# A change to a kernel

A Trainium2 kernel in raw Bass. Each change is traced through the code before it is run; then its result is given, and at the end why.

## The inputs

From the reference program:

~~~python
kernel_name = 'mk_gnn_preln_d2_gnn_r32_62fa8a'
~~~

The reference program's inputs, by name, type and shape:

~~~text
x: float32 [1250, 128]
src: int32 [20000]
dst: int32 [20000]
edge_attr_4: float32 [20000, 4]
L0_gnn_W: float32 [128, 128]
L0_gnn_b_W: float32 [128]
L0_gnn_a_src: float32 [128]
L0_gnn_a_dst: float32 [128]
L0_gnn_a_b: float32 [1]
L0_gnn_res_W: float32 [128, 128]
L0_gnn_res_b: float32 [128]
L0_gnn_Wi: float32 [384, 128]
L0_gnn_Wh_g: float32 [384, 128]
L0_gnn_bi: float32 [384]
L0_gnn_bh: float32 [384]
L1_gnn_W_edge: float32 [4, 128, 128]
L1_gnn_b_edge: float32 [4, 128]
L1_gnn_W_ih: float32 [384, 128]
L1_gnn_W_hh: float32 [384, 128]
L1_gnn_b_ih: float32 [384]
L1_gnn_b_hh: float32 [384]
~~~

## The kernel

This version passes the check below. Parts that the changes do not touch are left out, as marked.

~~~python
from contextlib import ExitStack
from collections import namedtuple
import numpy as np
import concourse.bass as bass
from concourse import mybir
ALU = mybir.AluOpType
ACT = mybir.ActivationFunctionType
AX = mybir.AxisListType
F32 = mybir.dt.float32
F16 = mybir.dt.float16
BF16 = mybir.dt.bfloat16
F8 = mybir.dt.float8e4
I32 = mybir.dt.int32
U16 = mybir.dt.uint16
P = 128
N = 1250
E = 20000
TYPES = 4
STEPS = 4
NT = -(-N // P)
NP = NT * P
LAST = N - (NT - 1) * P
ET = -(-E // P)
EFULL = E // P
EREST = E - EFULL * P
GROUP = 4
RING = 2 * GROUP
SLOW = 5
LANE_PART = 20
WIN = 64
SUB = WIN // 2
NW = NP // WIN
NS = NP // SUB
ETP = -(-ET // GROUP) * GROUP
assert ETP % LANE_PART == 0 and ETP % SLOW == 0
SLOTS = NW * ETP
CELLS = NT * WIN
HALF = CELLS // 2
CH = 256
NCH = NP // CH
BASE = 16
ROOM = 22627.0
UNIT = 512.0
LOW_NIBBLES = 0x0F0F
READY = 8
NG = (NCH + 1) // 2
SLOPE = 0.2
CEIL = 1e30
EPS = 1e-5
FAR = 1e30
LOWEST = -1e20
PAD_DST = 1 << 13
W_GAT, W_RES, W_GI, W_GH, W_IH, W_HH, W_EDGE, NWT = 0, 1, 2, 5, 8, 11, 14, 18
B_W, A_SRC, A_DST, B_RES, B_GI, B_GH, B_IH, B_HH, B_EDGE, NB = 0, 1, 2, 3, 4, 7, 10, 13, 16, 20
def build(nc, x, src, dst, attr, W, b_W, a_src, a_dst, a_b, res_W, res_b, Wi, Wh_g, bi, bh,
          W_edge, b_edge, W_ih, W_hh, b_ih, b_hh, out):
    with ExitStack() as ctx:
        def sb(name, shape, dt):
            return ctx.enter_context(nc.sbuf_tensor(name, shape, dt))
        def ps(name, shape, dt=F32):
            return ctx.enter_context(nc.psum_tensor(name, shape, dt))
        def sem(name):
            return ctx.enter_context(nc.semaphore(name))
        def sems(tag, names):
            return namedtuple("Semaphores", names)(*(sem(tag + n) for n in names.split()))
# ... lines 66 to 68 left out
        iota = sb("iota", [P, CELLS], F16)
# ... lines 70 to 82 left out
        def carve(shape, dt, size):
            lo, n = used[0], size * int(np.prod(shape))
            used[0] += n
            assert used[0] <= 2 * ETP * P
            v = store[:, lo // 2:(lo + n) // 2]
            if dt != BF16:
                v = v.bitcast(dt)
            names = "abcd"[:len(shape)]
            return v.rearrange(f"p ({' '.join(names)}) -> p {' '.join(names)}",
                               **dict(zip(names[1:], shape[1:]))) if len(shape) > 1 else v
# ... lines 93 to 117 left out
        half_hot = cell_hot[:].rearrange("p u c -> p (u c)")[:, 0:RING * HALF].rearrange("p (u c) -> p u c", u=RING)
# ... lines 119 to 123 left out
        count_sum = sb("count_sum", [P, NT], F32)
        excess = sb("excess", [P, NT * P], BF16)
# ... lines 126 to 136 left out
        absent = sb("absent", [P, NT * P], F32)
# ... lines 138 to 155 left out
        hn = sb("hn", [P, NT, P], F32)
        hT = sb("hT", [P, NP], F32)
        probT = sb("probT", [P, NP], F32)
# ... lines 159 to 163 left out
        Wh = sb("Wh", [P, NT, P + 1], F32)
        attn = sb("attn", [P, NT, P], F32)
        biasT = probT
        h1 = sb("h1", [P, NP], F32)
        edge_rows = sb("edge_rows", [P, TYPES * P], F32)
        edge_sq = sb("edge_sq", [P, TYPES], F32)
        edge_b = sb("edge_b", [P, TYPES], F32)
        edge_q = sb("edge_q", [P, 4], F32)
# ... lines 172 to 174 left out
        spread = attn[:, TYPES:2 * TYPES]
# ... lines 176 to 194 left out
        bcol = sb("bcol", [P, NB], F32)
        gb = sb("gb", [P, 2, 4], F32)
        x1 = wn[:, 0:NT]
        big = ps("big", [P, 4, 512])
        small = ps("small", [P, 4, 512])
        psA, psB, psC, psD = (small[:, q] for q in range(4))
        smallf = small[:].rearrange("p b c -> p (b c)")
        bigf = big[:].rearrange("p b c -> p (b c)")
        L = sems("ld_", "attr src dst x w0 w1 w2 w3 w4 w5 w6 bias ab out")
        C = sems("c_", "iota pads const ident ident16 free lane_no")
        S0 = sems("s0_", "chain lane_rows lanes_T lanes16 rows ranks ranks_T best best_T table fields_T fields b_diag "
                  "w_T w_sb bias_sb hn stats var rstd norm lanes "
                  "h_T h_sb b_cols proj_ps proj folded Wh_ps Wh s_ps s_rows s_flat s_dst s_lift")
        E1 = sems("e_", "sq link bound gates scale bias wide w_T w_sb spread rows_ps rows")
        K = sems("k_", "cellw taken pair slot window evac digits countT absent counted excess rowmax logit "
                 "lmax shift bent exps probs probT probsb agg denom recip attn")
        G = sems("g_", "a_ps aS gates rz z uu vv n dd ee h turn")
        T = sems("t_", "ps full hi lo")
        X = sems("x_", "ps sum stats mv var rstd norm hn hT_ps hT")
        F = sems("f_", "ps out")
        V = sems("v_", "total total_ps verdict general")
        Z = sems("z_", "start weights cells slot pair window counts sums kept biased zero nodes nodes_sb taken")
        block = ctx.enter_context(nc.Block())
        def fwin(f):
            return f.rearrange("p (i d) -> p i d", i=NT)
        def there(n):
            return not isinstance(n, int) or 0 <= n < NT
        def later(n, k=1):
            return not isinstance(n, int) or n >= k
        def edge_tiles(eng, j, ahead):
            word = eng.value_load(table[0:1, j:j + 1], min_val=0, max_val=65536 * (ETP + 1))
            first, second, tiles = eng.snap(word & 255), eng.snap((word >> 8) & 255), eng.snap(word >> 16)
            total = eng.alloc_register()
            eng.reg_mov(total, ahead + 2 * tiles)
            return (first, second, tiles, ahead), eng.snap(total, min_val=0, max_val=4 * NS * ETP)
        def sub_tile(first, k):
            return nc.s_assert_within(first + k, 0, ETP - GROUP, skip_runtime_bounds_check_because=
                                      "first is a tile of edges, and the groups from it on end within ETP")
        def slow_tile(s, J, t):
            return NT + (s * NT + J) * TYPES + t
        def slow_edges(n, half, k, u):
            return (n * 2 + half) * ETP + k * SLOW + u
        def cell_banks(layer, k):
            pair = k % 2 if layer == 1 else (0, 0, 1, 0, 1)[k]
            return ((big[:, 2], big[:, 3]), (psB, psC))[pair]
        def width(layer, c):
            return min(CH, N - c * CH) if layer == 1 else CH
        def gather_bank(s, c):
            return (psD, psA)[(NG * s + c // 2) % 2][:, c % 2 * CH:c % 2 * CH + width(1, c)]
        def nodes_bank(c):
            return big[:, c, 0:CH] if c < 2 else psA[:, 0:CH]
# ... lines 246 to 274 left out
        def _(pool):
# ... lines 276 to 292 left out
            def norm_scale():
                pool.wait_ge(S0.var, 1)
                g.tensor_tensor(rstd[:], var_e[:], power[:], ALU.pow).then_inc(S0.rstd, 1)
            pool.wait_ge(C.const, 5)
            norm_scale()
            pool.wait_ge(S0.bias_sb, 1)
            pool.wait_ge(E1.sq, 1)
            be = bcol[:, B_EDGE:B_EDGE + TYPES]
            g.tensor_tensor(edge_b[:], be, be, ALU.mult)
            g.tensor_scalar(edge_sq[:], edge_sq[:], 256.0, None, ALU.mult).then_inc(E1.link, 1)
            pool.wait_ge(E1.link, 1)
            g.tensor_tensor(edge_sq[:], edge_sq[:], edge_b[:], ALU.add).then_inc(E1.link, 1)
            pool.wait_ge(E1.link, 2)
            g.tensor_tensor(edge_q[:, 0:2], edge_sq[:, 0:2], edge_sq[:, 2:4], ALU.add).then_inc(E1.link, 1)
            pool.wait_ge(E1.link, 3)
            g.tensor_tensor(edge_q[:, 2:3], edge_q[:, 0:1], edge_q[:, 1:2], ALU.add).then_inc(E1.link, 1)
            pool.wait_ge(E1.link, 4)
            g.tensor_scalar(edge_q[:, 2:3], edge_q[:, 2:3], 1e-30, None, ALU.add).then_inc(E1.link, 1)
            pool.wait_ge(E1.link, 5)
            g.tensor_tensor(edge_q[:, 3:4], edge_q[:, 2:3], power[:, 0:1], ALU.pow).then_inc(E1.bound, 1)
            for l, (gi, gh) in enumerate(((B_GI, B_GH), (B_IH, B_HH))):
                g.tensor_tensor(gb[:, l, 0:2], bcol[:, gi:gi + 2], bcol[:, gh:gh + 2], ALU.add).then_inc(E1.gates, 1)
                g.tensor_scalar(gb[:, l, 2:3], bcol[:, gi + 2:gi + 3], 1.0, None, ALU.mult).then_inc(E1.gates, 1)
                g.tensor_scalar(gb[:, l, 3:4], bcol[:, gh + 2:gh + 3], 0.5, None, ALU.mult).then_inc(E1.gates, 1)
            pool.wait_ge(E1.gates, 6)
            g.tensor_scalar(gb[:, :, 0:2], gb[:, :, 0:2], 0.5, None, ALU.mult).then_inc(E1.gates, 1)
            pool.wait_ge(E1.scale, 1)
            g.tensor_tensor(edge_b[:], be, edge_up[:, 0:1].to_broadcast([P, TYPES]), ALU.mult).then_inc(E1.bias, 1)
            def chunk_scale(y, c):
                i = slice(2 * c, 2 * c + 2)
                pool.wait_ge(X.var, y + 1)
                g.tensor_tensor(rstd[:, i], var_e[:, i], power[:, i], ALU.pow).then_inc(X.rstd, 1)
            def slow_cells(n, J):
                pool.wait_ge(Z.window, 2 * n + 1)
                for half in range(2):
                    last = g.tensor_tensor(cell_w[:, half], fields[:, 2],
                                           base_w[:, bass.ds(2 * J + half, 1)].to_broadcast([P, ETP]), ALU.subtract)
                last.then_inc(Z.cells, 1)
            for c in range(NCH):
                chunk_scale(c, c)
            pool.wait_ge(V.general, 1)
            flag = pool.value_load(general[0:1, 0:1], min_val=0, max_val=1)
            with pool.If(flag):
# ... lines 336 to 344 left out
        def _(act):
# ... lines 346 to 366 left out
            def layernorm_relu(tiles):
                for i in tiles:
                    last = a.activation(hn[:, i], xn[:, i], ACT.Relu, bias=nmr[:, i:i + 1],
                                        scale=rstd[:, i:i + 1])
                return last
            def evac(J, half):
                act.wait_ge(K.window, 2 * J + half + 1)
                if J > 0:
                    act.wait_ge(K.digits, J)
                o = packed.rearrange("p (i d) -> p i d", i=NT)[:, :, half * WIN:(half + 1) * WIN]
                a.copy(o.rearrange("p i (b d) -> p b i d", b=2),
                       big[:, 2 * half:2 * half + 2, 0:HALF].rearrange("p b (i d) -> p b i d", d=SUB)
                       ).then_inc(K.evac, 1)
            def absences(n):
                act.wait_ge(K.countT, n + 1)
                if later(n):
                    act.wait_ge(K.exps, n)
                a.activation(absent[:], smallf[:, 0:NP], ACT.Relu, bias=far[:, 0:1], scale=-FAR).then_inc(K.absent, 1)
            def counts_out(n, total=None):
                if later(n):
                    act.wait_ge(K.probs, n)
                a.activation(count[:], smallf[:, 0:NP], ACT.Copy, accum_out=total).then_inc(K.counted, 1)
            def excesses(n):
                act.wait_ge(K.counted, n + 1)
                if n > 0:
                    act.wait_ge(K.excess, n)
                a.activation(excess[:], count[:], ACT.Relu, bias=few[:, 0:1],
                             accum_out=excess_sum[:, n:n + 1]).then_inc(K.excess, 1)
            def exponentials(n):
                act.wait_ge(K.bent, n + 1)
                act.wait_ge(K.shift, n + 1)
                if later(n):
                    act.wait_ge(K.probT, n)
                a.activation(exp_a[:], bent[:], ACT.Exp, bias=shift_col[:, 0:1]).then_inc(K.exps, 1)
            def probs_out(n):
                act.wait_ge(K.probT, n + 1)
                if later(n):
                    act.wait_ge(K.agg, n)
                a.copy(probT[:], smallf[:, 0:NP]).then_inc(K.probsb, 1)
            def attn_out(n, J):
                act.wait_ge(K.recip, n + 1)
                a.activation(attn[:, bass.ds(J, 1)].rearrange("p a d -> p (a d)"), psD[:, 0:P], ACT.Copy,
                             scale=denom_r[:, 0:1]).then_inc(K.attn, 1)
            def turn(J):
                if there(J - 1):
                    evac(J - 1, 1)
                if there(J - 3):
                    probs_out(J - 3)
                if there(J - 4):
                    attn_out(J - 4, J - 4)
                if there(J - 2):
                    exponentials(J - 2)
                if there(J):
                    evac(J, 0)
                if there(J - 1):
                    absences(J - 1)
                    counts_out(J - 1, count_sum[:, J - 1:J])
                    excesses(J - 1)
            act.wait_ge(S0.w_T, 1)
            a.copy(w_gat[:, 0:P], psA[:, 0:P])
            a.copy(wT[:, W_RES], psA[:, P:2 * P]).then_inc(S0.w_sb, 1)
            a.copy(bcol[:], psA[:, 2 * P:2 * P + NB]).then_inc(S0.bias_sb, 1)
            act.wait_ge(C.const, 5)
            act.wait_ge(S0.bias_sb, 1)
            a.activation(b_cols[:], ones[:], ACT.Copy, scale=bcol[:, B_W:B_W + 1]).then_inc(S0.b_cols, 1)
            act.wait_ge(C.ident, 1)
            a.activation(b_diag[:], ident[:], ACT.Copy, scale=bcol[:, B_W:B_W + 1]).then_inc(S0.b_diag, 1)
            act.wait_ge(S0.proj_ps, 1)
            a.copy(proj[:], psA[:, 0:4]).then_inc(S0.proj, 1)
            act.wait_ge(S0.proj, 1)
            act.wait_ge(L.ab, 16)
# ... lines 438 to 479 left out
            def attention_in(g, c):
                act.wait_ge(G.a_ps, g + 1)
                if g >= 2:
                    act.wait_ge(G.gates, g - 1)
                a.activation(aS[:, g % 2], big[:, c % 2, 0:CH], ACT.Identity,
                             bias=bcol[:, B_RES:B_RES + 1]).then_inc(G.aS, 1)
            def cell_gates(layer, g, q, k, w, first=False):
                bank_rz, bank_n = cell_banks(layer, k)
                act.wait_ge(G.gates, g + 1)
                if not first:
                    act.wait_ge(G.ee, g - 1)
                a.activation(rz[:, q, 0, 0:w], bank_rz[:, 0:w], ACT.Tanh, bias=gb[:, layer, 0:1], scale=0.5)
                a.activation(hnb[:, q, 0:w], bank_n[:, CH:CH + w], ACT.Identity, bias=gb[:, layer, 3:4],
                             scale=0.5).then_inc(G.rz, 1)
                a.activation(rz[:, q, 1, 0:w], bank_rz[:, CH:CH + w], ACT.Tanh, bias=gb[:, layer, 1:2],
                             scale=0.5).then_inc(G.z, 1)
            def cell_new(g, q, w, first=False):
                act.wait_ge(G.vv, g + 1)
                if not first:
                    act.wait_ge(G.h, g - 1)
                a.activation(nn[:, q, 0:w], vv[:, q, 0:w], ACT.Tanh).then_inc(G.n, 1)
            def first_gates(c):
                cell_gates(0, c, c % 2, c, CH, c < 2)
            def first_new(c):
                cell_new(c, c % 2, CH, c < 2)
            def second_norm(y, c):
                act.wait_ge(X.norm, y + 1)
                for i in (2 * c, 2 * c + 1):
                    last = a.activation(hn[:, i], x1[:, i], ACT.Relu, bias=nmr[:, i:i + 1], scale=rstd[:, i:i + 1])
                last.then_inc(X.hn, 1)
            def second_h(y, c):
                act.wait_ge(X.hT_ps, y + 1)
                a.copy(h1[:, c * CH:(c + 1) * CH], big[:, c % 2, 0:CH]).then_inc(X.hT, 1)
            def split_hi(s, i):
                act.wait_ge(T.full, NT * s + i + 1)
                a.copy(m16[s % 2][:, i, 0], full[:, i % 2]).then_inc(T.hi, 1)
            evac(NT - 1, 1)
            probs_out(NT - 3)
            attn_out(NT - 4, NT - 4)
            exponentials(NT - 2)
            absences(NT - 1)
            act.wait_ge(E1.gates, 7)
            attention_in(0, 0)
            counts_out(NT - 1, count_sum[:, NT - 1:NT])
            first_gates(0)
# ... lines 525 to 564 left out
            def slow_counts(n):
                act.wait_ge(Z.window, 2 * n + 3)
                o = count32.rearrange("p (i d) -> p i d", i=NT)
                for half in range(2):
                    last = a.copy(o[:, :, half * WIN:(half + 1) * WIN].rearrange("p i (b d) -> p b i d", b=2),
                                  big[:, 2 * half:2 * half + 2, 0:HALF].rearrange("p b (i d) -> p b i d", d=SUB))
                last.then_inc(Z.counts, 1)
            def step(s):
                for c in range(NCH):
                    g = NCH * (s + 1) + c
                    cell_gates(1, g, g % 2, g, width(1, c))
                    cell_new(g, g % 2, width(1, c))
                    if s < STEPS - 1:
                        for i in ((), (0, 1, 2, 3), (), (4, 5, 6, 7), (8, 9))[c]:
                            split_hi(s + 1, i)
# ... lines 580 to 617 left out
        def _(dve):
            v = nc.vector
            n = [0]
            def link(ins):
                n[0] += 1
                ins.then_inc(S0.chain, 1)
                dve.wait_ge(S0.chain, n[0])
# ... lines 625 to 668 left out
            def edge_scales():
                dve.wait_ge(E1.bound, 1)
                up, down = edge_up[:].bitcast(I32), edge_down[:, 0:1].bitcast(I32)
                link(v.tensor_scalar(edge_up[:], edge_q[:, 3:4], ROOM, None, ALU.mult))
                link(v.tensor_scalar(up, up, 23, 23, ALU.logical_shift_right, ALU.logical_shift_left))
                v.tensor_scalar(down, up, -1.0, float(263 << 23), ALU.mult, ALU.add).then_inc(E1.scale, 1)
            def window_cells(j, half):
                if j >= 2:
                    dve.wait_ge(K.pair, ends[j - 2])
                v.tensor_scalar(cell_w[:, half], fields[:, 2], -float(CELLS * j), None, ALU.add).then_inc(K.cellw, 1)
            dve.wait_ge(S0.stats, 1)
            v.tensor_scalar(var_e[:], mv[:, :, 1], EPS, None, ALU.add).then_inc(S0.var, 1)
            dve.wait_ge(S0.best_T, 1)
            dve.wait_ge(C.const, 5)
# ... lines 683 to 693 left out
            link(v.scalar_tensor_tensor(rg_n[:, 2], begin[:, :, 1], 256.0, begin[:, :, 0], ALU.mult, ALU.add))
            v.scalar_tensor_tensor(table[:], tiles_of, 65536.0, rg_n[:, 2], ALU.mult, ALU.add).then_inc(S0.table, 1)
            dve.wait_ge(S0.fields, 2)
            window_cells(0, 0)
# ... lines 698 to 704 left out
                                       lanes16[:, k:k + LANE_PART].unsqueeze(1).to_broadcast([P, P, LANE_PART]),
                                       lane_no[:], ALU.is_equal)
            last.then_inc(S0.lanes, 1)
            def one_hots(j, half, tiles_of):
                first, second, tiles, ahead = tiles_of
                dve.wait_ge(K.cellw, j + 1)
                dve.sem_inc(K.taken, 1)
                with dve.Fori(0, tiles, GROUP) as k:
                    before = dve.snap(ahead + 2 * k)
                    for b, begin in enumerate((first, second)):
                        tile = sub_tile(begin, k)
                        for u in range(0, GROUP, 2):
                            dve.wait_ge(K.slot, before + b * GROUP + u + 2)
                            for q in (u, u + 1):
                                last = v.tensor_scalar(half_hot[:, b * GROUP + q], iota[:, b * HALF:(b + 1) * HALF],
                                                       cell_w[:, half, bass.ds(tile + q, 1)],
                                                       fields[:, 1, bass.ds(tile + q, 1)],
                                                       ALU.is_equal, ALU.mult)
                            last.then_inc(K.pair, 2)
            def read_digits(n):
                dve.wait_ge(K.evac, 2 * n + 2)
                pk = packed.rearrange("p (i d) -> p i d", i=NT)
                v.tensor_scalar(nibbles[:, 0, :, n * P:(n + 1) * P], pk, LOW_NIBBLES, None, ALU.bitwise_and)
                v.tensor_scalar(nibbles[:, 1, :, n * P:(n + 1) * P], pk, 4, LOW_NIBBLES,
                                ALU.logical_shift_right, ALU.bitwise_and).then_inc(K.digits, 1)
            def row_max(n, J):
                dve.wait_ge(K.absent, n + 1)
                if not isinstance(n, int):
                    dve.sem_inc(Z.taken, 1)
                v.tensor_tensor_reduce(masked[:], s_rows[:], absent[:], 1.0, LOWEST, ALU.subtract, ALU.max,
                                       top_col[:, 0:1]).then_inc(K.rowmax, 1)
                dve.wait_ge(K.rowmax, n + 1)
                sd = s_dst[:, bass.ds(J, 1)]
                v.scalar_tensor_tensor(bent[:], masked[:], s_lift[:, bass.ds(J, 1)], s_flat[:], ALU.add,
                                       ALU.max).then_inc(K.bent, 1)
                v.scalar_tensor_tensor(logit_col[:], top_col[:], s_low[:, 0:1], sd, ALU.max, ALU.add).then_inc(K.logit, 1)
                dve.wait_ge(K.logit, n + 1)
                v.scalar_tensor_tensor(lmax_col[:], logit_col[:], SLOPE, logit_col[:], ALU.mult,
                                       ALU.max).then_inc(K.lmax, 1)
                dve.wait_ge(K.lmax, n + 1)
                if later(n):
                    dve.wait_ge(K.exps, n)
                v.scalar_tensor_tensor(shift_col[:], sd, SLOPE, lmax_col[:], ALU.mult,
                                       ALU.subtract).then_inc(K.shift, 1)
            def weigh(n):
                dve.wait_ge(K.exps, n + 1)
                dve.wait_ge(K.counted, n + 1)
                v.scalar_tensor_tensor(exp_a[:], exp_a[:], CEIL, count[:], ALU.min, ALU.mult).then_inc(K.probs, 1)
            def reciprocals(n):
                dve.wait_ge(K.agg, n + 1)
                v.tensor_scalar(denom[:], psD[:, P:P + 1], 1e-30, None, ALU.max).then_inc(K.denom, 1)
                dve.wait_ge(K.denom, n + 1)
                if later(n):
                    dve.wait_ge(K.attn, n)
                v.reciprocal(denom_r[:], denom[:]).then_inc(K.recip, 1)
            def next_range(j):
                if j < NW:
                    ranges[j], ends[j] = edge_tiles(dve, j, ends[j - 1])
            def turn(J):
                if there(J):
                    one_hots(2 * J, 0, ranges[2 * J])
                if there(J - 1):
                    read_digits(J - 1)
                if there(J + 1):
                    window_cells(2 * J + 2, 0)
                if there(J - 2):
                    weigh(J - 2)
                next_range(2 * J + 1)
                next_range(2 * J + 2)
                if there(J):
                    one_hots(2 * J + 1, 1, ranges[2 * J + 1])
                if there(J - 1):
                    row_max(J - 1, J - 1)
                if there(J + 1):
                    window_cells(2 * J + 3, 1)
                if there(J - 3):
                    reciprocals(J - 3)
            dve.wait_ge(S0.table, 1)
            dve.sem_inc(K.slot, RING)
            ranges, ends = {}, {-1: 0}
            next_range(0)
            for J in range(NT):
                turn(J)
                if J == 0:
                    dve.wait_ge(S0.s_dst, 1)
                    v.tensor_scalar(s_lift[:], s_dst[:], 1.0 - SLOPE, None, ALU.mult).then_inc(S0.s_lift, 1)
                    dve.wait_ge(S0.s_flat, 1)
                    v.tensor_reduce(s_low[:], s_rows[:], AX.X, ALU.min).then_inc(S0.s_lift, 1)
# ... lines 793 to 795 left out
            def totals():
                dve.wait_ge(K.counted, NT)
                dve.wait_ge(K.excess, NT)
                v.tensor_reduce(total[:, 0:1], count_sum[:], AX.X, ALU.add)
                v.tensor_reduce(total[:, 1:2], excess_sum[:], AX.X, ALU.add).then_inc(V.total, 1)
            def verdicts():
                dve.wait_ge(V.total_ps, 1)
                v.tensor_scalar(verdict[:, 0:1], psA[0:1, 0:1], float(E), None, ALU.not_equal)
                v.tensor_scalar(verdict[:, 1:2], psA[0:1, 1:2], 0.0, None, ALU.is_gt).then_inc(V.verdict, 1)
                dve.wait_ge(V.verdict, 1)
                v.tensor_tensor(general[:], verdict[:, 0:1], verdict[:, 1:2], ALU.max).then_inc(V.general, 1)
            def cell_front(layer, g, q, k, w, first=False):
                dve.wait_ge(G.rz, g + 1)
                if later(g):
                    dve.wait_ge(G.vv, g)
                v.scalar_tensor_tensor(uu[:, 0:w], rz[:, q, 0, 0:w], 1.0, hnb[:, q, 0:w], ALU.add,
                                       ALU.mult).then_inc(G.uu, 1)
                dve.wait_ge(G.uu, g + 1)
                if not first:
                    dve.wait_ge(G.n, g - 1)
                v.scalar_tensor_tensor(vv[:, q, 0:w], cell_banks(layer, k)[1][:, 0:w], gb[:, layer, 2:3], uu[:, 0:w],
                                       ALU.add, ALU.add).then_inc(G.vv, 1)
            def cell_back(layer, c, g, q, w):
                h = (hT, h1)[layer]
                cs = slice(c * CH, c * CH + w)
                dve.wait_ge(G.n, g + 1)
                v.tensor_tensor(dd[:, 0:w], h[:, cs], nn[:, q, 0:w], ALU.subtract).then_inc(G.dd, 1)
                dve.wait_ge(G.dd, g + 1)
                dve.wait_ge(G.z, g + 1)
                v.scalar_tensor_tensor(ee[:, 0:w], rz[:, q, 1, 0:w], 1.0, dd[:, 0:w], ALU.add,
                                       ALU.mult).then_inc(G.ee, 1)
                dve.wait_ge(G.ee, g + 1)
                v.scalar_tensor_tensor(h1[:, cs], ee[:, 0:w], 0.5, nn[:, q, 0:w], ALU.mult,
                                       ALU.add).then_inc(G.h, 1)
            def first_front(c):
                cell_front(0, c, c % 2, c, CH, c < 2)
            def first_back(c):
                cell_back(0, c, c, c % 2, CH)
            def layer_sum(y, c):
                i = slice(2 * c, 2 * c + 2)
                dve.wait_ge(X.ps, y + 1)
                v.tensor_tensor(x1[:, i], xn[:, i], nodes_bank(c).rearrange("p (i d) -> p i d", d=P),
                                ALU.add).then_inc(X.sum, 1)
                dve.wait_ge(X.sum, y + 1)
                for i in (2 * c, 2 * c + 1):
                    last = v.bn_stats(stats[:, i], x1[:, i])
                last.then_inc(X.stats, 1)
            def variances(y, c):
                dve.wait_ge(X.stats, y + 1)
                for i in (2 * c, 2 * c + 1):
                    last = v.bn_aggr(mv[:, i], stats[:, i])
                last.then_inc(X.mv, 1)
                dve.wait_ge(X.mv, y + 1)
                i = slice(2 * c, 2 * c + 2)
                v.tensor_scalar(var_e[:, i], mv[:, i, 1], EPS, None, ALU.add).then_inc(X.var, 1)
            def second_norm(y, c):
                i = slice(2 * c, 2 * c + 2)
                dve.wait_ge(X.rstd, y + 1)
                v.scalar_tensor_tensor(nmr[:, i], mv[:, i, 0], -1.0, rstd[:, i], ALU.mult, ALU.mult).then_inc(X.norm, 1)
            def features_in(s, i):
                n = NT * s + i
                dve.wait_ge(T.ps, n + 1)
                if n >= 2:
                    dve.wait_ge(T.lo, n - 1)
                v.tensor_tensor(full[:, i % 2], big[:, i % 2], edge_rows[:], ALU.add).then_inc(T.full, 1)
            def split_lo(s, i):
                dve.wait_ge(T.hi, NT * s + i + 1)
                v.tensor_tensor(m16[s % 2][:, i, 1], full[:, i % 2], m16[s % 2][:, i, 0],
                                ALU.subtract).then_inc(T.lo, 1)
            read_digits(NT - 1)
            weigh(NT - 2)
            row_max(NT - 1, NT - 1)
            reciprocals(NT - 3)
            dve.wait_ge(E1.gates, 7)
            first_front(0)
            weigh(NT - 1)
            first_back(0)
# ... lines 873 to 932 left out
            def outputs(c):
                dve.wait_ge(F.ps, c + 1)
                v.tensor_tensor(xn[:, 2 * c:2 * c + 2], x1[:, 2 * c:2 * c + 2],
                                big[:, c % 2, 0:CH].rearrange("p (i d) -> p i d", d=P), ALU.add).then_inc(F.out, 1)
            def messages_in(s, c, g):
                w = width(1, c)
                dve.wait_ge(G.a_ps, g + 1)
                dve.wait_ge(G.gates, g - 1)
                v.tensor_scalar(aS[:, g % 2, 0:w], gather_bank(s, c), edge_down[:, 0:1], None,
                                ALU.mult).then_inc(G.aS, 1)
            def step(s):
                g = NCH * (s + 1)
                def front(c):
                    cell_front(1, g + c, (g + c) % 2, g + c, width(1, c))
                def back(c):
                    cell_back(1, c, g + c, (g + c) % 2, width(1, c))
                def features(*tiles):
                    if s < STEPS - 1:
                        for i in tiles:
                            features_in(s + 1, i)
                def splits(*tiles):
                    if s < STEPS - 1:
                        for i in tiles:
                            split_lo(s + 1, i)
                def out_chunk(c):
                    if s == STEPS - 1:
                        outputs(c)
# ... lines 960 to 989 left out
            def slow_messages_in(c, g, q):
                dve.wait_ge(G.a_ps, g + 1)
                dve.wait_ge(G.gates, g - 1)
                v.scalar_tensor_tensor(aS[:, q], psA[:, 0:CH], edge_down[:, 1:2], biasT[:, c * CH:(c + 1) * CH],
                                       ALU.mult, ALU.add).then_inc(G.aS, 1)
# ... lines 995 to 1044 left out
        def _(pe):
# ... lines 1046 to 1065 left out
            def spans():
                for lo in range(0, NP, 512):
                    yield lo, min(NP, lo + 512)
# ... lines 1069 to 1100 left out
            def score_rows():
                pe.wait_ge(S0.Wh, 1)
                pe.wait_ge(S0.s_dst, 1)
                for lo, hi in spans():
                    last = mm(smallf[:, lo:hi], a_rows[:], hT[:, lo:hi], start=True, stop=True)
                last.then_inc(S0.s_ps, 1)
            def window(j, half, tiles_of):
                if later(j, 2):
                    pe.wait_ge(K.evac, j - 1)
                for b in range(2):
                    mm(big[:, 2 * half + b, 0:2], zero16[:, 0:P], zero16[:, 0:2], start=True, stop=False,
                       skip_group_check=True)
                first, second, tiles, ahead = tiles_of
                with pe.Fori(0, tiles, GROUP) as k:
                    before = pe.snap(ahead + 2 * k)
                    for b, begin in enumerate((first, second)):
                        tile = sub_tile(begin, k)
                        for u in range(0, GROUP, 2):
                            pe.wait_ge(K.pair, before + b * GROUP + u + 2)
                            for q in (u, u + 1):
                                last = mm(big[:, 2 * half + b, 0:HALF],
                                          lane_hot[:, :, bass.ds(tile + q, 1)].rearrange("p l a -> p (l a)"),
                                          half_hot[:, b * GROUP + q], start=False, stop=False, skip_group_check=True)
                            last.then_inc(K.slot, 2)
                for b in range(2):
                    last = mm(big[:, 2 * half + b, 0:2], zero16[:, 0:P], zero16[:, 0:2], start=False, stop=True,
                              skip_group_check=True)
                last.then_inc(K.window, 1)
            def count_turn(n):
                pe.wait_ge(K.digits, n + 1)
                if n >= 2:
                    pe.wait_ge(K.probsb, n - 1)
                else:
                    pe.wait_ge(S0.s_rows, 1)
                for i in range(NT):
                    for q in range(TYPES):
                        last = mm(smallf[:, i * P:(i + 1) * P], A8[:, q // 2, i, n * P:(n + 1) * P, q % 2], ident16[:],
                                  start=(q == 0), stop=(q == TYPES - 1), skip_group_check=True)
                last.then_inc(K.countT, 1)
            def prob_turn(n, counted):
                pe.wait_ge(K.probs, n + 1)
                pe.wait_ge(K.absent, counted)
                pe.wait_ge(K.counted, counted)
                for i in range(NT):
                    last = t_.transpose(smallf[:, i * P:(i + 1) * P], exp_a[:, i * P:(i + 1) * P], ident[:])
                last.then_inc(K.probT, 1)
            def aggregate(n):
                pe.wait_ge(K.probsb, n + 1)
                if later(n):
                    pe.wait_ge(K.attn, n)
                for i in range(NT):
                    last = mm(psD[:, 0:P + 1], probT[:, i * P:(i + 1) * P], Wh[:, i], start=(i == 0),
                              stop=(i == NT - 1), skip_group_check=True)
                last.then_inc(K.agg, 1)
            def edge_weights():
                pe.wait_ge(E1.wide, 1)
                for t in range(TYPES):
                    last = t_.transpose(psD[:, t * P:(t + 1) * P], wn[:, W_EDGE + t], ident[:])
                last.then_inc(E1.w_T, 1)
            def edge_biases():
                pe.wait_ge(E1.w_sb, 1)
                pe.wait_ge(E1.spread, 1)
                mm(psD, ones[:], spread.rearrange("p t o -> p (t o)"), start=True, stop=True).then_inc(E1.rows_ps, 1)
            ahead = [0]
            def next_window(j, half):
                tiles_of, ahead[0] = edge_tiles(pe, j, ahead[0])
                window(j, half, tiles_of)
            def turn(J):
                if there(J):
                    next_window(2 * J, 0)
                if J == 0:
                    score_rows()
                if there(J - 1):
                    count_turn(J - 1)
                if there(J - 3):
                    aggregate(J - 3)
                if there(J):
                    next_window(2 * J + 1, 1)
                if there(J - 2):
                    prob_turn(J - 2, min(J, NT))
            pe.wait_ge(S0.lanes, 1)
            pe.wait_ge(C.ident16, 1)
            pe.wait_ge(S0.w_sb, 4)
            for J in range(NT):
                turn(J)
                if J == 1:
                    edge_weights()
                if J == 2:
                    edge_biases()
                    pe.wait_ge(E1.rows, 1)
            def gates_h(layer, g, c, k):
                h = (hT, h1)[layer][:, c * CH:c * CH + width(layer, c)]
                wh, w = (W_GH, W_HH)[layer], width(layer, c)
                bank_rz, bank_n = cell_banks(layer, k)
                mm(bank_n[:, CH:CH + w], wT[:, wh + 2], h, start=True, stop=True, skip_group_check=True)
                mm(bank_rz[:, 0:w], wT[:, wh], h, start=True, stop=False, skip_group_check=True)
                mm(bank_rz[:, CH:CH + w], wT[:, wh + 1], h, start=False, stop=False, skip_group_check=True)
            def gates_x(layer, g, c, k, q):
                wx, w = (W_GI, W_IH)[layer], width(layer, c)
                bank_rz, bank_n = cell_banks(layer, k)
                a = aS[:, q, 0:w]
                pe.wait_ge(G.aS, g + 1)
                mm(bank_rz[:, 0:w], wT[:, wx], a, start=False, stop=True, skip_group_check=True)
                mm(bank_n[:, 0:w], wT[:, wx + 2], a, start=True, stop=True, skip_group_check=True)
                mm(bank_rz[:, CH:CH + w], wT[:, wx + 1], a, start=False, stop=True,
                   skip_group_check=True).then_inc(G.gates, 1)
            def cell_free(g):
                pe.wait_ge(G.vv, g + 1)
                pe.wait_ge(G.z, g + 1)
            def residual(c, attended):
                pe.wait_ge(K.attn, attended)
                mm(big[:, c % 2, 0:CH], wT[:, W_RES], hT[:, c * CH:(c + 1) * CH], start=True, stop=False,
                   skip_group_check=True)
                for i in range(2):
                    last = mm(big[:, c % 2, i * P:(i + 1) * P], attn[:, 2 * c + i], ident[:], start=False, stop=(i == 1),
                              skip_group_check=True)
                last.then_inc(G.a_ps, 1)
            def nodes_turn(g, c):
                pe.wait_ge(G.h, g + 1)
                for i in range(2):
                    last = t_.transpose(nodes_bank(c)[:, i * P:(i + 1) * P],
                                        h1[:, c * CH + i * P:c * CH + (i + 1) * P], ident[:])
                last.then_inc(X.ps, 1)
            def hidden_turn(y, c):
                pe.wait_ge(X.hn, y + 1)
                for i in range(2):
                    last = t_.transpose(big[:, c % 2, i * P:(i + 1) * P], hn[:, 2 * c + i], ident[:])
                last.then_inc(X.hT_ps, 1)
            def features(s, i):
                if s == 0:
                    pe.wait_ge(X.hT, i // 2 + 1)
                else:
                    pe.wait_ge(G.h, NCH * s + i // 2 + 1)
                    pe.wait_ge(T.full, NT * s + i - 1)
                mm(big[:, i % 2], h1[:, i * P:(i + 1) * P], wT[:, W_EDGE:NWT].rearrange("p t o -> p (t o)"),
                   start=True, stop=True).then_inc(T.ps, 1)
# ... lines 1237 to 1250 left out
                                      stop=(i == NT - 1 and part == 1 and t == TYPES - 1), skip_group_check=True)
                if tiles[-1] == NT - 1:
                    last.then_inc(G.a_ps, end - first)
            residual(0, 2)
            pe.wait_ge(K.evac, NW)
            gates_h(0, 0, 0, 0)
            count_turn(NT - 1)
# ... lines 1258 to 1336 left out
            def slow_count_turn(n, J):
                pe.wait_ge(Z.counts, J + 2)
                pe.wait_ge(K.probsb, n)
                for i in range(NT):
                    last = t_.transpose(smallf[:, i * P:(i + 1) * P], count32[:, i * P:(i + 1) * P], ident[:])
                last.then_inc(K.countT, 1)
            def out_turn(c, g):
                pe.wait_ge(G.h, g + 1)
                for i in range(2):
                    last = t_.transpose(big[:, c % 2, i * P:(i + 1) * P],
                                        h1[:, c * CH + i * P:c * CH + (i + 1) * P], ident[:])
                last.then_inc(F.ps, 1)
# ... lines 1349 to 1351 left out
                def next_features(*tiles):
                    if more:
                        for i in tiles:
                            features(s + 1, i)
                def cells_h(c):
                    cell_free(max(g + c - 2, NCH - 1))
                    gates_h(1, g + c, c, g + c)
                def cells_x(c):
                    gates_x(1, g + c, c, g + c, (g + c) % 2)
                def out_chunk(c):
                    if not more:
                        if c >= 2:
                            pe.wait_ge(F.out, c - 1)
                        out_turn(c, g + c)
# ... lines 1366 to 1473 left out
INPUTS = ["x", "src", "dst", "edge_attr_4", "L0_gnn_W", "L0_gnn_b_W", "L0_gnn_a_src", "L0_gnn_a_dst",
# ... lines 1475 to 1477 left out
def kernel(**inputs):
# ... lines 1479 to 1483 left out
    for name in INPUTS:
        a = np.ascontiguousarray(inputs[name])
        arrays["in_" + name] = a
        args.append(nc.dram_tensor("in_" + name, a.shape, mybir.dt.from_np(a.dtype), kind="ExternalInput").ap())
    o = nc.dram_tensor("out_0", (N, P), F32, kind="ExternalOutput").ap()
# ... lines 1489 to 1491 left out
~~~

## The check

Each version is built for the chip and then run in the instruction-level simulator with its race detector on. The run must end, and the outputs must be finite and agree with the reference within bounds. A version can fail by a data race, a semaphore race, a deadlock, NaN or inf, wrong values, a read of memory that it has not written, or a refusal by the build. The simulator fills memory that was never written with NaN and refuses most reads of bytes that still belong to an earlier tile. The race detector takes semaphore waits and drains, with what follows from them, as order. Queue order serves between TensorE's matmuls and transposes, except in the row-tile case below; on another engine it does not order a compute instruction's write after an earlier compute instruction's read, whatever the distance. It also counts as data races, when nothing orders them, two engines on one PSUM bank and 32-partition quadrant, reads included; two matmuls from different row tiles of one tiling mode into one bank and quadrant; and two Pool instructions in which different Q7 cores both read or both write the same 16 partitions, the cores being counted from each operand's start partition. A wait on an engine's compute instruction covers its earlier compute instructions. Most reads of SBUF or PSUM bytes last written under another tensor's name are refused, padding included.

## Change 1, to the kernel above

~~~diff
--- before.py
+++ after.py
@@ -165,6 +165,7 @@
         attn = sb("attn", [P, NT, P], F32)
         biasT = probT
         h1 = sb("h1", [P, NP], F32)
+        half_hots = (half_hot, h1[:].bitcast(BF16).rearrange("p (u c) -> p u c", u=RING))
         edge_rows = sb("edge_rows", [P, TYPES * P], F32)
         edge_sq = sb("edge_sq", [P, TYPES], F32)
         edge_b = sb("edge_b", [P, TYPES], F32)
@@ -205,8 +206,8 @@
         S0 = sems("s0_", "chain lane_rows lanes_T lanes16 rows ranks ranks_T best best_T table fields_T fields b_diag "
                   "w_T w_sb bias_sb hn stats var rstd norm lanes "
                   "h_T h_sb b_cols proj_ps proj folded Wh_ps Wh s_ps s_rows s_flat s_dst s_lift")
-        E1 = sems("e_", "sq link bound gates scale bias wide w_T w_sb spread rows_ps rows")
-        K = sems("k_", "cellw taken pair slot window evac digits countT absent counted excess rowmax logit "
+        E1 = sems("e_", "sq link bound scale bias wide w_T w_sb spread rows_ps rows")
+        K = sems("k_", "cellw taken pair_a pair_b slot_a slot_b window evac digits countT absent counted excess rowmax logit "
                  "lmax shift bent exps probs probT probsb agg denom recip attn")
         G = sems("g_", "a_ps aS gates rz z uu vv n dd ee h turn")
         T = sems("t_", "ps full hi lo")
@@ -219,6 +220,8 @@
             return f.rearrange("p (i d) -> p i d", i=NT)
         def there(n):
             return not isinstance(n, int) or 0 <= n < NT
+        def probs_place(n):
+            return hn[:].rearrange("p i d -> p (i d)") if isinstance(n, int) and n % 2 == 0 else probT[:]
         def later(n, k=1):
             return not isinstance(n, int) or n >= k
         def edge_tiles(eng, j, ahead):
@@ -310,12 +313,6 @@
             g.tensor_scalar(edge_q[:, 2:3], edge_q[:, 2:3], 1e-30, None, ALU.add).then_inc(E1.link, 1)
             pool.wait_ge(E1.link, 5)
             g.tensor_tensor(edge_q[:, 3:4], edge_q[:, 2:3], power[:, 0:1], ALU.pow).then_inc(E1.bound, 1)
-            for l, (gi, gh) in enumerate(((B_GI, B_GH), (B_IH, B_HH))):
-                g.tensor_tensor(gb[:, l, 0:2], bcol[:, gi:gi + 2], bcol[:, gh:gh + 2], ALU.add).then_inc(E1.gates, 1)
-                g.tensor_scalar(gb[:, l, 2:3], bcol[:, gi + 2:gi + 3], 1.0, None, ALU.mult).then_inc(E1.gates, 1)
-                g.tensor_scalar(gb[:, l, 3:4], bcol[:, gh + 2:gh + 3], 0.5, None, ALU.mult).then_inc(E1.gates, 1)
-            pool.wait_ge(E1.gates, 6)
-            g.tensor_scalar(gb[:, :, 0:2], gb[:, :, 0:2], 0.5, None, ALU.mult).then_inc(E1.gates, 1)
             pool.wait_ge(E1.scale, 1)
             g.tensor_tensor(edge_b[:], be, edge_up[:, 0:1].to_broadcast([P, TYPES]), ALU.mult).then_inc(E1.bias, 1)
             def chunk_scale(y, c):
@@ -400,9 +397,11 @@
                 a.activation(exp_a[:], bent[:], ACT.Exp, bias=shift_col[:, 0:1]).then_inc(K.exps, 1)
             def probs_out(n):
                 act.wait_ge(K.probT, n + 1)
-                if later(n):
+                if not isinstance(n, int):
                     act.wait_ge(K.agg, n)
-                a.copy(probT[:], smallf[:, 0:NP]).then_inc(K.probsb, 1)
+                elif n >= 2:
+                    act.wait_ge(K.agg, n - 1)
+                a.copy(probs_place(n), smallf[:, 0:NP]).then_inc(K.probsb, 1)
             def attn_out(n, J):
                 act.wait_ge(K.recip, n + 1)
                 a.activation(attn[:, bass.ds(J, 1)].rearrange("p a d -> p (a d)"), psD[:, 0:P], ACT.Copy,
@@ -412,15 +411,16 @@
                     evac(J - 1, 1)
                 if there(J - 3):
                     probs_out(J - 3)
+                if there(J - 2):
+                    exponentials(J - 2)
                 if there(J - 4):
                     attn_out(J - 4, J - 4)
-                if there(J - 2):
-                    exponentials(J - 2)
+                if there(J - 1):
+                    absences(J - 1)
+                    counts_out(J - 1, count_sum[:, J - 1:J])
                 if there(J):
                     evac(J, 0)
                 if there(J - 1):
-                    absences(J - 1)
-                    counts_out(J - 1, count_sum[:, J - 1:J])
                     excesses(J - 1)
             act.wait_ge(S0.w_T, 1)
             a.copy(w_gat[:, 0:P], psA[:, 0:P])
@@ -504,6 +504,7 @@
                 cell_new(c, c % 2, CH, c < 2)
             def second_norm(y, c):
                 act.wait_ge(X.norm, y + 1)
+                act.wait_ge(K.agg, NT - 1)
                 for i in (2 * c, 2 * c + 1):
                     last = a.activation(hn[:, i], x1[:, i], ACT.Relu, bias=nmr[:, i:i + 1], scale=rstd[:, i:i + 1])
                 last.then_inc(X.hn, 1)
@@ -518,7 +519,6 @@
             attn_out(NT - 4, NT - 4)
             exponentials(NT - 2)
             absences(NT - 1)
-            act.wait_ge(E1.gates, 7)
             attention_in(0, 0)
             counts_out(NT - 1, count_sum[:, NT - 1:NT])
             first_gates(0)
@@ -674,7 +674,7 @@
                 v.tensor_scalar(down, up, -1.0, float(263 << 23), ALU.mult, ALU.add).then_inc(E1.scale, 1)
             def window_cells(j, half):
                 if j >= 2:
-                    dve.wait_ge(K.pair, ends[j - 2])
+                    dve.wait_ge((K.pair_a, K.pair_b)[half], ends[j - 2])
                 v.tensor_scalar(cell_w[:, half], fields[:, 2], -float(CELLS * j), None, ALU.add).then_inc(K.cellw, 1)
             dve.wait_ge(S0.stats, 1)
             v.tensor_scalar(var_e[:], mv[:, :, 1], EPS, None, ALU.add).then_inc(S0.var, 1)
@@ -705,8 +705,16 @@
                                        lanes16[:, k:k + LANE_PART].unsqueeze(1).to_broadcast([P, P, LANE_PART]),
                                        lane_no[:], ALU.is_equal)
             last.then_inc(S0.lanes, 1)
+            def gate_biases():
+                dve.wait_ge(S0.bias_sb, 1)
+                for l, (gi, gh) in enumerate(((B_GI, B_GH), (B_IH, B_HH))):
+                    link(v.tensor_tensor(gb[:, l, 0:2], bcol[:, gi:gi + 2], bcol[:, gh:gh + 2], ALU.add))
+                    v.tensor_scalar(gb[:, l, 0:2], gb[:, l, 0:2], 0.5, None, ALU.mult)
+                    v.tensor_copy(gb[:, l, 2:3], bcol[:, gi + 2:gi + 3])
+                    link(v.tensor_scalar(gb[:, l, 3:4], bcol[:, gh + 2:gh + 3], 0.5, None, ALU.mult))
             def one_hots(j, half, tiles_of):
                 first, second, tiles, ahead = tiles_of
+                slot, pair = ((K.slot_a, K.pair_a), (K.slot_b, K.pair_b))[half]
                 dve.wait_ge(K.cellw, j + 1)
                 dve.sem_inc(K.taken, 1)
                 with dve.Fori(0, tiles, GROUP) as k:
@@ -714,13 +722,13 @@
                     for b, begin in enumerate((first, second)):
                         tile = sub_tile(begin, k)
                         for u in range(0, GROUP, 2):
-                            dve.wait_ge(K.slot, before + b * GROUP + u + 2)
+                            dve.wait_ge(slot, before + b * GROUP + u + 2)
                             for q in (u, u + 1):
-                                last = v.tensor_scalar(half_hot[:, b * GROUP + q], iota[:, b * HALF:(b + 1) * HALF],
+                                last = v.tensor_scalar(half_hots[half][:, b * GROUP + q], iota[:, b * HALF:(b + 1) * HALF],
                                                        cell_w[:, half, bass.ds(tile + q, 1)],
                                                        fields[:, 1, bass.ds(tile + q, 1)],
                                                        ALU.is_equal, ALU.mult)
-                            last.then_inc(K.pair, 2)
+                            last.then_inc(pair, 2)
             def read_digits(n):
                 dve.wait_ge(K.evac, 2 * n + 2)
                 pk = packed.rearrange("p (i d) -> p i d", i=NT)
@@ -759,33 +767,33 @@
                 v.reciprocal(denom_r[:], denom[:]).then_inc(K.recip, 1)
             def next_range(j):
                 if j < NW:
-                    ranges[j], ends[j] = edge_tiles(dve, j, ends[j - 1])
+                    ranges[j], ends[j] = edge_tiles(dve, j, ends[j - 2])
             def turn(J):
+                if there(J - 1):
+                    read_digits(J - 1)
                 if there(J):
                     one_hots(2 * J, 0, ranges[2 * J])
-                if there(J - 1):
-                    read_digits(J - 1)
                 if there(J + 1):
                     window_cells(2 * J + 2, 0)
+                if there(J - 4):
+                    reciprocals(J - 4)
                 if there(J - 2):
                     weigh(J - 2)
                 next_range(2 * J + 1)
                 next_range(2 * J + 2)
                 if there(J):
                     one_hots(2 * J + 1, 1, ranges[2 * J + 1])
+                if there(J + 1):
+                    window_cells(2 * J + 3, 1)
                 if there(J - 1):
                     row_max(J - 1, J - 1)
-                if there(J + 1):
-                    window_cells(2 * J + 3, 1)
-                if there(J - 3):
-                    reciprocals(J - 3)
             dve.wait_ge(S0.table, 1)
-            dve.sem_inc(K.slot, RING)
-            ranges, ends = {}, {-1: 0}
+            ranges, ends = {}, {-2: 0, -1: 0}
             next_range(0)
             for J in range(NT):
                 turn(J)
                 if J == 0:
+                    gate_biases()
                     dve.wait_ge(S0.s_dst, 1)
                     v.tensor_scalar(s_lift[:], s_dst[:], 1.0 - SLOPE, None, ALU.mult).then_inc(S0.s_lift, 1)
                     dve.wait_ge(S0.s_flat, 1)
@@ -863,10 +871,10 @@
                 v.tensor_tensor(m16[s % 2][:, i, 1], full[:, i % 2], m16[s % 2][:, i, 0],
                                 ALU.subtract).then_inc(T.lo, 1)
             read_digits(NT - 1)
+            reciprocals(NT - 4)
             weigh(NT - 2)
             row_max(NT - 1, NT - 1)
             reciprocals(NT - 3)
-            dve.wait_ge(E1.gates, 7)
             first_front(0)
             weigh(NT - 1)
             first_back(0)
@@ -1111,17 +1119,18 @@
                     mm(big[:, 2 * half + b, 0:2], zero16[:, 0:P], zero16[:, 0:2], start=True, stop=False,
                        skip_group_check=True)
                 first, second, tiles, ahead = tiles_of
+                slot, pair = ((K.slot_a, K.pair_a), (K.slot_b, K.pair_b))[half]
                 with pe.Fori(0, tiles, GROUP) as k:
                     before = pe.snap(ahead + 2 * k)
                     for b, begin in enumerate((first, second)):
                         tile = sub_tile(begin, k)
                         for u in range(0, GROUP, 2):
-                            pe.wait_ge(K.pair, before + b * GROUP + u + 2)
+                            pe.wait_ge(pair, before + b * GROUP + u + 2)
                             for q in (u, u + 1):
                                 last = mm(big[:, 2 * half + b, 0:HALF],
                                           lane_hot[:, :, bass.ds(tile + q, 1)].rearrange("p l a -> p (l a)"),
-                                          half_hot[:, b * GROUP + q], start=False, stop=False, skip_group_check=True)
-                            last.then_inc(K.slot, 2)
+                                          half_hots[half][:, b * GROUP + q], start=False, stop=False, skip_group_check=True)
+                            last.then_inc(slot, 2)
                 for b in range(2):
                     last = mm(big[:, 2 * half + b, 0:2], zero16[:, 0:P], zero16[:, 0:2], start=False, stop=True,
                               skip_group_check=True)
@@ -1149,7 +1158,7 @@
                 if later(n):
                     pe.wait_ge(K.attn, n)
                 for i in range(NT):
-                    last = mm(psD[:, 0:P + 1], probT[:, i * P:(i + 1) * P], Wh[:, i], start=(i == 0),
+                    last = mm(psD[:, 0:P + 1], probs_place(n)[:, i * P:(i + 1) * P], Wh[:, i], start=(i == 0),
                               stop=(i == NT - 1), skip_group_check=True)
                 last.then_inc(K.agg, 1)
             def edge_weights():
@@ -1161,26 +1170,28 @@
                 pe.wait_ge(E1.w_sb, 1)
                 pe.wait_ge(E1.spread, 1)
                 mm(psD, ones[:], spread.rearrange("p t o -> p (t o)"), start=True, stop=True).then_inc(E1.rows_ps, 1)
-            ahead = [0]
+            ahead = [0, 0]
             def next_window(j, half):
-                tiles_of, ahead[0] = edge_tiles(pe, j, ahead[0])
+                tiles_of, ahead[half] = edge_tiles(pe, j, ahead[half])
                 window(j, half, tiles_of)
             def turn(J):
+                if there(J - 1):
+                    count_turn(J - 1)
                 if there(J):
                     next_window(2 * J, 0)
                 if J == 0:
                     score_rows()
-                if there(J - 1):
-                    count_turn(J - 1)
-                if there(J - 3):
-                    aggregate(J - 3)
                 if there(J):
                     next_window(2 * J + 1, 1)
                 if there(J - 2):
                     prob_turn(J - 2, min(J, NT))
+                if there(J - 3):
+                    aggregate(J - 3)
             pe.wait_ge(S0.lanes, 1)
             pe.wait_ge(C.ident16, 1)
             pe.wait_ge(S0.w_sb, 4)
+            pe.sem_inc(K.slot_a, RING)
+            pe.sem_inc(K.slot_b, RING)
             for J in range(NT):
                 turn(J)
                 if J == 1:
@@ -1251,6 +1262,7 @@
                                       stop=(i == NT - 1 and part == 1 and t == TYPES - 1), skip_group_check=True)
                 if tiles[-1] == NT - 1:
                     last.then_inc(G.a_ps, end - first)
+            pe.wait_ge(K.evac, NW - 1)
             residual(0, 2)
             pe.wait_ge(K.evac, NW)
             gates_h(0, 0, 0, 0)
~~~

### Trace

1. Hunks in order.
- `half_hots` adds a BF16 view of `h1` as the half 1 ring.
- `E1.gates` goes. `K.pair` and `K.slot` become `_a` and `_b`.
- `probs_place(n)`: `hn` for an even int n, else `probT`.
- Pool loses the `gb` block, and its readers lose the `E1.gates` waits.
- ACT: `probs_out` waits and place; `turn` order; `second_norm` waits `K.agg` 9.
- DVE: `window_cells`, `gate_biases`, `one_hots`, `ends[j - 2]`, `turn` order, tail `reciprocals(NT - 4)`.
- PE: `window`, `aggregate`, `ahead[half]`, `turn` order, both slot seeds, and `K.evac` 19 before `residual(0, 2)`.

2. Ring size. CELLS = 10*64 = 640, HALF = 320, RING = 8. The ring needs 8*320*2 = 5120 bytes, and `h1` holds 1280*4 = 5120 bytes per partition. The view keeps the name `h1`, and DVE writes each 320-column slot before PE reads it. No new tensor is allocated.

3. Can `h1` be overwritten while window 19 reads it? `first_back(0)` writes it after `G.n`, which follows `G.vv`, `G.rz` and `G.gates`. `G.gates` is a matmul PE issues after window 19, and the Trainium skill (TensorE page) says matmuls complete in program order. Closed for the printed uses. Any setup use of `h1` on left-out lines is not judged.

4. Slot and pair counts, with 8 tiles in window 0 and 4 in window 2. Trip k=0 has before=0 and DVE waits slot_a 2, 4, 6, 8, all met by `pe.sem_inc(K.slot_a, RING)`. Trip k=4 has before=8; its first wait is 10, the seed plus one matmul pair that read slots 0 and 1. Window 0 ends at 16. Window 2 starts with `ends[0]`=16, and its first wait is 18 = 8+10, so five pairs are done; slots 0 and 1 were last read by pair five. PE waits pair_a 18 for the same one-hots. Half 1 starts at `ends[-1]`=0 and `ahead[1]`=0. The last windows, 18 and 19, follow `ends[16]` and `ends[17]`.

5. Can a wait be met by different increments? No matmul can increment slot_a before its pair_a, which needs the seed. Each pair semaphore has one producer. `window_cells(2, 0)` waits pair_a at `ends[0]`, so the reads of `cell_w[:, 0]` are complete; `window_cells(3, 1)` does the same with pair_b and `ends[1]`. `K.cellw` still rises in window order.

6. Gate biases. `gate_biases` waits `S0.bias_sb`. The sum goes through `link`, so the in-place 0.5 multiply reads settled data; the closing `link` covers the multiply and the copy. The operands are SBUF and legal for Vector. ACT reads `gb` long after `K.bent`, which DVE raises after these links. DVE's own reads follow the link. This replaces the removed `E1.gates` 7 waits.

7. Turn order, J=5. ACT `evac(4,1)` waits window 10, raised at the end of PE turn 4, and gives evac 10. DVE `read_digits(4)` gives digits 5. PE `count_turn(4)` needs digits 5 and probsb 3, which is `probs_out(2)`, second in ACT turn 5; that needs probT 3 from PE turn 4 and agg 1. Window 10 needs evac 9, done in ACT turn 4. `exponentials(3)` needs bent 4 from DVE turn 4 and probT 3. `attn_out(1)` needs recip 2, from `reciprocals(1)` after `one_hots(10)`; agg 2 came in PE turn 4. `counts_out(4)` needs probs 4 from `weigh(3)`. `prob_turn(3,5)` needs absent 5 and counted 5, neither held behind it. `aggregate(2)` needs probsb 3 and attn 2. No cycle appears.

8. The first trips: `count_turn(1)` has no probsb wait, yet ACT reads `smallf` in `absences(0)` and `counts_out(0)`. Its digits 2 needs evac 4, whose `evac(1,1)` is issued after both reads; a wait on it covers them. The prob transposes of node tile 0 come later in turn 2. Closed.

9. Does `counts_out(n)` overwrite `count` while `excesses(n-1)` reads it? ACT queue order is no cover. At J=5, `absences(4)` waits countT 5, which needs digits 5, which needs `evac(4,1)`, issued after `excesses(3)`. The moved `evac(J,0)` is not needed for this. `packed` is still guarded by `K.digits`.

10. Probability buffers. n=2 into `hn` waits agg 1, so `aggregate(0)` has read it; n=3 into `probT` waits agg 2; n=9 waits agg 8, so `aggregate(7)` is done. `hn` is [P,10,128] F32, exactly 1280 columns. The setup's transposes of `hn` on PE precede probT 1. `second_norm` waits agg 9, meaning `aggregate(8)`, the last reader of `hn`. A non-int n uses `probT` and waits agg n. Whether `probs_out(8)` precedes the first `second_norm` stands on left-out ACT lines.

11. psD. `aggregate(n)` waits attn n, so `attn_out(n-1)` and the earlier `reciprocals(n-1)` have read the bank. `reciprocals(n)` waits agg n+1, which also orders the reuse of `denom`; ACT and Vector therefore do not read psD together. The edge matmuls into psD end with the `E1.rows` wait before turn 3.

12. Tail. DVE turn 9 ends at `reciprocals(5)`; the tail adds 6, then 7, so ACT `attn_out(6)` gets recip 7. PE `residual` writes big bank 0, which `evac(9,0)` reads. That evac now comes after `counts_out(8)`, so `prob_turn`'s counted 9 no longer covers it, but `pe.wait_ge(K.evac, NW - 1)` does. `evac(9,0)` waits window 19, already issued. Banks 2 and 3 still wait evac 20. `count_turn(9)` needs probsb 8, from `probs_out(7)` with agg 6; nothing circles.

13. Weighing: no printed line yields a fault. The riskiest new accesses are `hn` reuse, closed by agg n-1 and agg 9, and bank 0 in `residual`, closed by evac 19. What remains is hidden setup use of `h1` and the hidden tail position of `second_norm`. The forecast is a pass.

Verdict before the run: it passes the check (chance of passing: 80 in 100).

### Result

The version passed the check.

## Why change 1 passed

A near version failed with a data race:

~~~text
PsumBankConflict: PSUM bank conflict (core 0): PE WRITE(big) and the earlier Activation READ(big) both use PSUM bank 0, partitions 0-31, and nothing orders them: the earlier instruction is Activation instruction #125 and engine PE is only synchronized with Activation instructions through #124.
Prior Instruction I-488 : ACT TensorCopy wait:S[k_digits]>=9 out=[dt.uint16@digit_words_set:[[2560, 128], [32, 2], [128, 10], [1, 32]]] in=[dt.float32@big_set:[[2048, 128], [512, 2], [1, 320]]]  update:S[k_evac]++1
[cut]
~~~

From that version to this one:

~~~diff
--- before.py
+++ after.py
@@ -1263,4 +1263,5 @@
                 if tiles[-1] == NT - 1:
                     last.then_inc(G.a_ps, end - first)
+            pe.wait_ge(K.evac, NW - 1)
             residual(0, 2)
             pe.wait_ge(K.evac, NW)
~~~

The easiest place to break was PSUM bank 0 of `big` at the start of the tail. In ACT `turn`, the change puts `evac(J, 0)` after `absences(J - 1)` and `counts_out(J - 1, ...)`. At J=9 that makes `evac(9, 0)` later than `counts_out(8)`.

PE's last wait on counts before `residual(0, 2)` is in `prob_turn(7, 9)`, namely `pe.wait_ge(K.counted, counted)` with 9. In the old order it also covered `evac(9, 0)`; now it stops just short. `K.attn` 2 is earlier still. `residual` writes `big[:, 0, 0:CH]`, which that evacuation reads.

The near version lacks `pe.wait_ge(K.evac, NW - 1)`. Its message names an ACT read of two banks of `big`, 320 columns each, waiting for `k_digits` 9: this is `evac(9, 0)`. PE is synchronized only through #124, likely `counts_out(8)`, and the read is #125. The PE write is likely the first matmul of `residual(0, 2)`.

NW is 20 and `evac(9, 0)` makes the nineteenth `K.evac` increment, so the added wait for 19 orders exactly this read. The deciding rule, two engines on one bank and quadrant with nothing ordering them, comes from the message and from the Trainium skill's PSUM page.

On a chip. No chip run of this version is shown, and a pass in the simulator leaves that open.

The trace in hindsight. The forecast was right. Step 12 decided it: it saw that "`prob_turn`'s counted 9 no longer covers it" and closed bank 0 with the wait for evac 19, which the near run confirms.

One detail in step 7 is false: "window 10, raised at the end of PE turn 4". `K.window` reaches 10 in `next_window(9, 1)`, before `prob_turn(2, 4)` and `aggregate(1)` of that turn. The absence of a cycle is unaffected.

Steps 3, 10 and 13 leaned on left-out lines: setup uses of `h1` and `hn`, and the place of the first `second_norm` after `probs_out(8)`. For the checked run the pass settles these doubts. The ring counts in step 4 recount correctly.

To carry over. When a PSUM evacuation is moved later on its engine's queue, check each later write to those banks for a wait that had covered the evacuation only through its old position, and recount the semaphore value that covers it now.
